# A change to a kernel

A Trainium2 kernel in raw Bass for eight cores. Each change is traced through the code before it is run; then its result is given, and at the end why.

## The inputs

From the reference program:

~~~python
kernel_name = 'mk_seq_postln_d1_jaxref_2048_bd54ba'
def setup_inputs(seed: int = 0):
    np.random.seed(seed)
    _w = jnp.asarray
    def _L0_attn_setup():
        import jax, jax.numpy as jnp
        import numpy as np
        B, T, D = (4, 2048, 2048)
        HS, NH, NG = (128, 16, 4)
        R = NH // NG
        key = jax.random.key(seed)
        ks = jax.random.split(key, 8)
        s = 0.02
        return {'x': jax.random.normal(ks[0], (B, T, D), dtype=jnp.float32), 'WQ': jax.random.normal(ks[1], (HS * NH, D), dtype=jnp.float32) * s, 'bQ': jax.random.normal(ks[2], (HS * NH,), dtype=jnp.float32) * s, 'WK': jax.random.normal(ks[3], (HS * NG, D), dtype=jnp.float32) * s, 'bK': jax.random.normal(ks[4], (HS * NG,), dtype=jnp.float32) * s, 'WV': jax.random.normal(ks[5], (HS * NG, D), dtype=jnp.float32) * s, 'bV': jax.random.normal(ks[6], (HS * NG,), dtype=jnp.float32) * s, 'proj': jax.random.normal(ks[7], (HS * NH, D), dtype=jnp.float32) * s}
    _L0_attn_in = _L0_attn_setup()
    def _L0_ffn_setup():
        import jax, jax.numpy as jnp
        import numpy as np
        HIDDEN = 2048
        INTER = 5632
        B, S = (2, 2048)
        def _ternary(key, shape):
            return jax.random.randint(key, shape, -1, 2).astype(jnp.float32)
        key = jax.random.key(seed)
        ks = jax.random.split(key, 7)
        x = jax.random.normal(ks[0], (B, S, HIDDEN), dtype=jnp.float32)
        gate_w = _ternary(ks[1], (INTER, HIDDEN))
        up_w = _ternary(ks[2], (INTER, HIDDEN))
        down_w = _ternary(ks[3], (HIDDEN, INTER))
        gate_s = jax.random.uniform(ks[4], (INTER,), minval=0.01, maxval=0.1, dtype=jnp.float32)
        up_s = jax.random.uniform(ks[5], (INTER,), minval=0.01, maxval=0.1, dtype=jnp.float32)
        down_s = jax.random.uniform(ks[6], (HIDDEN,), minval=0.01, maxval=0.1, dtype=jnp.float32)
        return {'x': x, 'gate_w': gate_w, 'up_w': up_w, 'down_w': down_w, 'gate_s': gate_s, 'up_s': up_s, 'down_s': down_s}
    _L0_ffn_in = _L0_ffn_setup()
    _d = {
        "L0_attn_x": _L0_attn_in["x"],
        "L0_attn_WQ": _L0_attn_in["WQ"],
        "L0_attn_bQ": _L0_attn_in["bQ"],
        "L0_attn_WK": _L0_attn_in["WK"],
        "L0_attn_bK": _L0_attn_in["bK"],
        "L0_attn_WV": _L0_attn_in["WV"],
        "L0_attn_bV": _L0_attn_in["bV"],
        "L0_attn_proj": _L0_attn_in["proj"],
        "L0_ffn_gate_w": _L0_ffn_in["gate_w"],
        "L0_ffn_up_w": _L0_ffn_in["up_w"],
        "L0_ffn_down_w": _L0_ffn_in["down_w"],
        "L0_ffn_gate_s": _L0_ffn_in["gate_s"],
        "L0_ffn_up_s": _L0_ffn_in["up_s"],
        "L0_ffn_down_s": _L0_ffn_in["down_s"],
    }
    _x0 = _d["L0_attn_x"]
    _d["L0_attn_x"] = jax.random.normal(jax.random.fold_in(jax.random.key(seed), 1), (2, 4096, 2048), dtype=_x0.dtype)
    del _x0
    return _d
~~~

## The kernel

This version passes the check below. Parts that the changes do not touch are left out, as marked.

~~~python
import math
import numpy as np
import ml_dtypes
import concourse.bass as bass
import concourse.mybir as mybir
from concourse.bass_utils import run_bass_kernel_spmd
F32 = mybir.dt.float32
BF16 = mybir.dt.bfloat16
AF = mybir.ActivationFunctionType
OP = mybir.AluOpType
AX = mybir.AxisListType
D = 2048
CT = 16
DQ = 512
T = 4096
NQ = 1024
NT = 8
IT = 44
EPS = 1e-5
RSQ = math.sqrt(128.0)
NEG = -1.0e30
BASE = 16512
KB = 1024
class Prog:
    def __init__(self, nc):
        self.nc = nc
        self.sems = {}
        self.cnt = {}
        self.q = {"sync": [], "gpsimd": [], "scalar": [], "tensor": [], "vector": []}
        self.own = {"tensor": "pe", "vector": "ve", "scalar": "se", "gpsimd": "ge"}
    def sem(self, name):
        if name not in self.sems:
            self.sems[name] = self.nc.alloc_semaphore(name)
            self.cnt[name] = 0
        return name
    def op(self, eng, fn, waits=(), inc=True):
        name = self.sem(self.own[eng]) if inc else None
        self.q[eng].append((fn, [w for w in waits if w is not None], name, 1))
        if not inc:
            return None
        self.cnt[name] += 1
        return (name, self.cnt[name])
    def pe(self, fn, waits=(), inc=False):
        return self.op("tensor", fn, waits, inc)
    def ve(self, fn, waits=(), inc=True):
        return self.op("vector", fn, waits, inc)
    def se(self, fn, waits=(), inc=True):
        return self.op("scalar", fn, waits, inc)
    def dma(self, eng, fn, sem, waits=()):
        name = self.sem(sem)
        self.q[eng].append((fn, [w for w in waits if w is not None], name, 16))
        self.cnt[name] += 16
        return (name, self.cnt[name])
    def wait(self, eng, waits):
        self.q[eng].append((None, [w for w in waits if w is not None], None, 0))
    def emit(self):
        with self.nc.Block() as blk:
            for eng, items in self.q.items():
                def body(e, items=items):
                    seen = {}
                    for fn, waits, name, k in items:
                        for s, v in waits:
                            if seen.get(s, 0) < v:
                                e.wait_ge(self.sems[s], v)
                                seen[s] = v
                        if fn is not None:
                            ins = fn(e)
                            if name is not None:
                                ins.then_inc(self.sems[name], k)
# ... lines 70 to 72 left out
def build_program():
    nc = bass.Bass("TRN2", target_bir_lowering=False)
    def din(name, shape, dt=F32):
        return nc.dram_tensor(name, shape, dt, kind="ExternalInput").ap()
    xT = din("xT", [NT, 128, CT, 512])
    xq = din("xq", [NT, 128, D])
    wkd = din("wkd", [128, CT, DQ])
    wvd = din("wvd", [128, CT, DQ])
    wqd = din("wqd", [CT, 128, 4, DQ])
    prd = din("prd", [4, 4, 128, 4, 512])
# ... lines 83 to 93 left out
    outd = nc.dram_tensor("outd", [NQ, D], F32, kind="ExternalOutput").ap()
    x1fd = nc.dram_tensor("x1fd", [NQ, D], F32, kind="Internal").ap()
    out_r = outd.rearrange("(q p) o -> q p o", p=128)
    x1f_r = x1fd.rearrange("(q p) o -> q p o", p=128)
    x1f_c = x1fd.rearrange("(q p) o -> p q o", p=128)
    def sb(name, shape, dt, kb):
        return nc.alloc_sbuf_tensor_at(name, [128] + shape, dt, offset=BASE + int(kb * KB))
    KV = [80, 88, 96, 104, 112, 120, 24, 16]
    kT = [sb("kT%d" % j, [4, 512], BF16, KV[j]) for j in range(NT)]
    vv = [sb("vv%d" % j, [4, 512], BF16, KV[j] + 4) for j in range(NT)]
    wk = sb("wk", [CT, DQ], BF16, 0)
    wv = sb("wv", [CT, DQ], BF16, 64)
    wqs = sb("wqs", [CT, DQ], BF16, 152)
    xown = sb("xown", [CT, 512], BF16, 16)
    xown4 = sb("xown4", [CT, 128], BF16, 192)
    xch = [sb("xch0", [CT, 512], BF16, 32), sb("xch1", [CT, 512], BF16, 48)]
    stg = [sb("stg%d" % i, [4, 512], F32, 168 + 8 * i) for i in range(3)]
    pjs = sb("pjs", [4, D], BF16, 128)
    qT = sb("qT", [4, NQ], BF16, 144)
    qn = [sb("qn0", [DQ], BF16, 205), sb("qn1", [DQ], BF16, 196)]
    LSC = [sb("lsc0", [4, 512], F32, 32), sb("lsc1", [3, 512], F32, 40)]
    LPP = [sb("lpp0", [4, 512], BF16, 184), sb("lpp1", [3, 512], BF16, 188)]
    LZN = sb("lzn", [512], BF16, 46)
    USC = sb("usc_", [8, 512], F32, 152)
    UPP = sb("upp", [8, 512], BF16, 184)
    UZN = sb("uzn", [512], BF16, 78)
    x1b = sb("x1b", [D], BF16, 74)
    y1 = [sb("y10", [D], F32, 168), sb("y11", [D], F32, 176)]
    pt = [sb("pt%d" % i, [4, 128], BF16, 192 + i) for i in range(4)]
    zT = [sb("zT%d" % i, [4, 128], BF16, 196 + i) for i in range(4)]
    x1T = [sb("x1T0", [CT, 512], BF16, 0), sb("x1T1", [CT, 512], BF16, 16)]
    gu = [sb("gu%d" % i, [2, CT, 128], BF16, 32 + 8 * i) for i in range(4)]
# ... lines 126 to 130 left out
    dsb = [sb("dsb0", [512], F32, 200), sb("dsb1", [512], F32, 202)]
    bvb = sb("bvb", [DQ], F32, 200)
    bqb = sb("bqb", [DQ], F32, 202)
    msk = sb("msk", [512], BF16, 204)
    o = 206.0
    def small(name, shape, dt=F32, size=4):
        nonlocal o
        t = sb(name, shape, dt, o)
        o += -(-math.prod(shape) * size // 32) * 32 / KB
        return t
# ... lines 141 to 149 left out
    rec = small("rec", [NT])
    st = small("st", [2, 4, 6])
    mv = small("mv", [2, 2])
    ve_ = small("vpe", [2])
    lnv = small("lnv", [2])
    rstd = small("rstd", [2])
# ... lines 156 to 159 left out
    bank = [nc.alloc_psum_tensor("pb%d" % i, [128, 512], F32) for i in range(8)]
    bankb = [b[:].bitcast(BF16) for b in bank]
    P = Prog(nc)
    bf = [None] * 8
    t_wk, t_wv = [None] * CT, [None] * CT
    t_x = [[None] * CT for _ in range(NT)]
    def load_piece(dst, src, lo, hi, sem, table, waits=()):
        tk = P.dma("gpsimd", lambda e: e.dma_start(out=dst[:, lo:hi, :], in_=src[:, lo:hi, :]),
                   sem, waits)
        for ct in range(lo, hi):
            table[ct] = tk
    def load_x(j, waits):
        for p in range(4):
            load_piece(xch[j % 2], xT[j], 4 * p, 4 * p + 4, "x%d_%d" % (j % 2, p), t_x[j],
                       waits if p == 0 else ())
    cuts0 = [0, 1, 2, 4, 6, 8, 10, 12, 14, 16]
    for p, (lo, hi) in enumerate(zip(cuts0, cuts0[1:])):
        load_piece(wk, wkd, lo, hi, "wk%d" % p, t_wk)
        load_piece(xch[0], xT[0], lo, hi, "xa%d" % p, t_x[0])
        load_piece(wv, wvd, lo, hi, "wv%d" % p, t_wv)
    load_x(1, [t_x[0][10]])
    t_c = {}
    def const(nm, dst, src, waits=()):
        t_c[nm] = P.dma("sync", lambda e: e.dma_start(out=dst, in_=src), "c_" + nm, waits)
    const("bkc", bkc[:], bkd)
    const("bq16", bq16[:], bqd, [t_x[0][4]])
    for nm, dst, src in (("idb", idb[:], idbd), ("msk", msk[:], mskd), ("gsc", gsc[:], gsd),
                         ("usc", usc[:], usd), ("bvb", bvb[:], bvr.broadcast_to([128, DQ]))):
        const(nm, dst, src)
    const("bqr", stg[0][:], bqr.unsqueeze(0).broadcast_to([128, 4, DQ]), [t_x[1][15]])
    t_bqc = P.ve(lambda e: e.tensor_reduce(bqc[:], bq16[:], axis=AX.X, op=OP.add), [t_c["bq16"]])
    t_stg = [None, None, None]
    t_wq, t_pj = [None] * CT, [None] * 16
    fold_q = []
    def stage(src, table, i, dst, b, gate=None):
        tl = P.dma("sync", lambda e: e.dma_start(out=stg[b][:], in_=src), "stg%d" % b,
                   [t_stg[b], gate])
        fold_q.append((b, tl, table, i, dst))
    def fold():
        b, tl, table, i, dst = fold_q.pop(0)
        t1 = P.ve(lambda e: e.tensor_add(stg[b][:, 0:2, :], stg[b][:, 0:2, :], stg[b][:, 2:4, :]),
                  [tl])
        t_stg[b] = table[i] = P.ve(
            lambda e: e.tensor_add(dst, stg[b][:, 0, :], stg[b][:, 1, :]), [t1])
    n_wq = n_pj = 0
    def stage_wq(gate=None):
        nonlocal n_wq
        i = n_wq
        n_wq += 1
        stage(wqd[i], t_wq, i, wqs[:, i, :], (i + 1) % 3, gate)
    def stage_pj():
        nonlocal n_pj
        i = n_pj
        n_pj += 1
        g, c = i // 4, i % 4
        stage(prd[g, c], t_pj, i, pjs[:, g, c * 512:(c + 1) * 512], i % 2)
    def folds_wq(n):
        for _ in range(n):
            fold()
            if n_wq < CT:
                stage_wq()
    def folds_pj(n):
        for _ in range(n):
            fold()
            if n_pj < 16:
                stage_pj()
    t_kT = [[None] * 4 for _ in range(NT)]
    t_vv = [None] * 32
    t_own = [None] * 5
    t_qT = [None] * NT
    t_kv = [None] * NT
    def evac_k(j, dq, bk, tm):
        t_kT[j][dq] = bf[bk] = P.se(lambda e: e.activation(
            out=kT[j][:, dq, :], in_=bank[bk][:], func=AF.Identity,
            bias=bkc[:, dq:dq + 1]), [tm, t_c["bkc"]])
    def evac_v(j, sv, bk, tm):
        t_vv[j * 4 + sv] = bf[bk] = P.ve(lambda e: e.tensor_add(
            vv[j][:, sv, :], bank[bk][:], bvb[:]), [tm, t_c["bvb"]])
    def mm_k(j, dq, ct, bk, waits, inc):
        return P.pe(lambda e: e.matmul(
            bank[bk][:], wk[:, ct, dq * 128:(dq + 1) * 128], xch[j % 2][:, ct, :],
            start=(ct == 0), stop=(ct == CT - 1)), waits, inc)
    def mm_v(j, sv, ct, bk, waits, inc):
        return P.pe(lambda e: e.matmul(
            bank[bk][:], xch[j % 2][:, ct, sv * 128:(sv + 1) * 128], wv[:, ct, :],
            start=(ct == 0), stop=(ct == CT - 1)), waits, inc)
    def k_group(j, dq, bk):
        for ct in range(CT):
            tm = mm_k(j, dq, ct, bk, [t_x[j][ct], bf[bk] if ct == 0 else None], ct == CT - 1)
        evac_k(j, dq, bk, tm)
    def v_group(j, sv, bk):
        for ct in range(CT):
            tm = mm_v(j, sv, ct, bk, [t_wv[ct], bf[bk] if ct == 0 else None], ct == CT - 1)
        evac_v(j, sv, bk, tm)
        t_kv[j] = tm
    def k_outer(j):
        for ct in range(CT):
            for dq in range(4):
                tm = mm_k(j, dq, ct, dq, [t_x[j][ct], bf[dq] if ct == 0 else None], ct == CT - 1)
                if ct == CT - 1:
                    evac_k(j, dq, dq, tm)
    def own_copy(j):
        dst = xown[:, :, j * 128:(j + 1) * 128] if j < 4 else xown4[:]
        t_own[j] = P.ve(lambda e: e.tensor_copy(dst, xch[j % 2][:, :, 0:128]),
                        [t_x[j][ct] for ct in range(CT)])
    def kv_first():
        for ct in range(CT):
            last = ct == CT - 1
            for dq in range(4):
                tm = mm_k(0, dq, ct, dq, [t_wk[ct], t_x[0][ct]], last)
                if last:
                    evac_k(0, dq, dq, tm)
            for sv in range(4):
                tm = mm_v(0, sv, ct, 4 + sv, [t_wv[ct]], last)
                if last:
                    evac_v(0, sv, 4 + sv, tm)
        t_kv[0] = tm
        own_copy(0)
    def q_batch():
        for ct in range(CT):
            for dq in range(4):
                tm = P.pe(lambda e, ct=ct, dq=dq: e.matmul(
                    bank[dq][:], wqs[:, ct, dq * 128:(dq + 1) * 128], xown[:, ct, :],
                    start=(ct == 0), stop=(ct == CT - 1)),
                    [t_wq[ct], t_own[3], bf[dq]] if ct == 0 else [t_wq[ct]], ct == CT - 1)
                if ct == CT - 1:
                    t_qT[0] = bf[dq] = P.se(lambda e, dq=dq: e.activation(
                        out=qT[:, dq, 0:512], in_=bank[dq][:], func=AF.Identity,
                        bias=bqc[:, dq:dq + 1]), [tm, t_bqc])
        for i in range(1, 4):
            t_qT[i] = t_qT[0]
    t_qn = [None] * NT
    t_bqb = None
    def q_tile(i, bk):
        src = xown4[:] if i == 4 else xch[i % 2][:, :, 0:128]
        for ct in range(CT):
            tm = P.pe(lambda e, ct=ct: e.matmul(
                bank[bk][:], src[:, ct, :], wqs[:, ct, :],
                start=(ct == 0), stop=(ct == CT - 1)),
                [bf[bk], t_wq[CT - 1], t_own[4]] if ct == 0 else (), ct == CT - 1)
        if i > 4:
            t_kv[i] = tm
        t_qn[i] = bf[bk] = P.ve(lambda e: e.tensor_add(qn[i % 2][:], bank[bk][:], bqb[:]),
                                [tm, t_bqb, t_qT[i - 2]])
    def q_turn(i, bk):
        for dq in range(4):
            tm = P.pe(lambda e, dq=dq: e.transpose(
                bankb[bk][:, dq * 128:(dq + 1) * 128], qn[i % 2][:, dq * 128:(dq + 1) * 128],
                idb[:]), [bf[bk], t_qn[i], t_c["idb"]] if dq == 0 else (), dq == 3)
        t_qT[i] = bf[bk] = P.se(lambda e: e.activation(
            out=qT[:, :, i * 128:(i + 1) * 128],
            in_=bankb[bk][:, 0:512].rearrange("p (d t) -> p d t", d=4), func=AF.Copy), [tm])
    kv_first()
    stage_wq(t_x[1][15])
    stage_wq()
    for j in range(1, 7):
        load_x(j + 1, [t_kv[j - 1], t_own[j - 1] if j - 1 <= 4 else None])
        if j == 1:
            k_outer(j)
        else:
            for dq in range(4):
                k_group(j, dq, dq)
                if j == 6 and dq == 0:
                    q_turn(5, 6)
                    q_turn(4, 7)
        for sv in range(4):
            v_group(j, sv, 4 + sv)
        if j <= 4:
            own_copy(j)
        if j == 1:
            t = P.ve(lambda e: e.tensor_add(stg[0][:, 0:2, :], stg[0][:, 0:2, :], stg[0][:, 2:4, :]),
                     [t_c["bqr"]])
            t_bqb = t_stg[0] = P.ve(
                lambda e: e.tensor_add(bqb[:], stg[0][:, 0, :], stg[0][:, 1, :]), [t])
            stage_wq()
        if j < 5:
            folds_wq([0, 3, 4, 4, 5][j])
        if j == 4:
            stage_pj()
            stage_pj()
        if j == 5:
            q_batch()
            q_tile(5, 4)
            q_tile(4, 5)
            folds_pj(4)
        if j == 6:
            folds_pj(4)
    order = [3, 2, 1, 0, 7, 6, 5, 4]
    place = {i: m for m, i in enumerate(order)}
    S_BANKS, T_BANKS, Z_BANK, PJ_BANKS = [2, 3], [4, 5], 6, [7, 6]
    ns = nt = npj = npt = 0
    t_sc = {}
    t_pp = {}
    t_zn_free = None
    t_pt = [None] * 4
    t_zT = [None] * 4
    t_zTr = [None] * NT
    t_exp = [None] * NT
    t_z = [None] * NT
    t_zn = [None] * NT
    t_x1b = [None] * NT
    t_xb_free = None
    t_st1 = [None] * NT
    t_xq = [None] * NT
    t_x1T = [None] * NT
    t_stat = [None] * NT
    t_norm = [None] * NT
    t_n = [None] * NT
    def sc_of(i):
        return (USC, "u") if i > 3 else (LSC[(3 - i) % 2], (3 - i) % 2)
    def pp_of(i):
        return (UPP, "u") if i > 3 else (LPP[(3 - i) % 2], (3 - i) % 2)
    def load_xq(m):
        i = order[m]
        t_xq[i] = P.dma("sync", lambda e: e.dma_start(out=y1[m % 2][:], in_=xq[i]), "xq%d" % (m % 2),
                        [t_st1[order[m - 2]], t_x1b[order[m - 2]]] if m >= 2 else t_stg[0:2])
    def scores(i):
        nonlocal ns
        b = place[i] % 2
        buf, key = sc_of(i)
        for c in range(i, -1, -1):
            bk = S_BANKS[ns % 2]
            ns += 1
            for dq in range(4):
                tm = P.pe(lambda e, c=c, dq=dq, bk=bk: e.matmul(
                    bank[bk][:], qT[:, dq, i * 128:(i + 1) * 128], kT[c][:, dq, :],
                    start=(dq == 0), stop=(dq == 3 and c < i)),
                    [bf[bk], t_qT[i], t_kT[c][3]] if dq == 0 else (), dq == 3 and c < i)
            if c == i:
                tm = P.pe(lambda e, bk=bk: e.matmul(
                    bank[bk][:], idb[:], msk[:], start=False, stop=True), [t_c["msk"], t_c["idb"]], True)
            tv = bf[bk] = P.ve(lambda e, c=c, bk=bk: e.tensor_scalar(
                out=buf[:, i - c, :], in0=bank[bk][:], scalar1=1.0, scalar2=None,
                op0=OP.mult, op1=OP.max, accum_out=mx[:, b, c:c + 1]), [tm, t_sc.get(key)])
        tn = P.ve(lambda e: e.tensor_reduce(
            nmx[:, i:i + 1], mx[:, b, 0:i + 1], axis=AX.X, op=OP.max, negate=True), [tv])
        pb, pkey = pp_of(i)
        n = i + 1
        cuts = [(0, (n + 1) // 2, 0), ((n + 1) // 2, n, 1)] if n > 2 else [(0, n, 0)]
        te = []
        for lo, hi, h in cuts:
            te.append(P.se(lambda e, lo=lo, hi=hi, h=h: e.activation(
                out=pb[:, lo:hi, :], in_=buf[:, lo:hi, :], func=AF.Exp,
                bias=nmx[:, i:i + 1], scale=1.0, accum_out=sm[:, i, h:h + 1]), [tn, t_pp.get(pkey)]))
        t_sc[key] = te[-1]
        t_exp[i] = [te[0] if p < cuts[0][1] else te[-1] for p in range(n)]
    def turn_p(i, c):
        nonlocal nt, npt
        pb, pkey = pp_of(i)
        bk = T_BANKS[nt % 2]
        nt += 1
        r = npt % 4
        npt += 1
        for j in range(4):
            tm = P.pe(lambda e, j=j: e.transpose(
                bankb[bk][:, j * 128:(j + 1) * 128], pb[:, i - c, j * 128:(j + 1) * 128], idb[:]),
                [bf[bk], t_exp[i][i - c]] if j == 0 else (), j == 3)
        t_pp[pkey] = tm
        tv = bf[bk] = P.se(lambda e: e.activation(
            out=pt[r][:].rearrange("p j t -> p (j t)"), in_=bankb[bk][:, 0:512], func=AF.Copy),
            [tm, t_pt[r]])
        return r, tv
    def values(i, hooks=None):
        hooks = hooks or {}
        cs = list(range(i, -1, -1))
        ready = {}
        for m in range(len(cs) + 2):
            if m < len(cs):
                ready[m] = turn_p(i, cs[m])
            if m >= 2:
                c = cs[m - 2]
                r, tv = ready[m - 2]
                for j in range(4):
                    first, last = m == 2 and j == 0, m == len(cs) + 1 and j == 3
                    tm = P.pe(lambda e, c=c, r=r, j=j, first=first, last=last: e.matmul(
                        bank[Z_BANK][:], pt[r][:, j, :], vv[c][:, j, :],
                        start=first, stop=last),
                        [tv, t_vv[c * 4 + 3], bf[Z_BANK] if first else None] if j == 0 else (), j == 3)
                t_pt[r] = tm
            if m in hooks:
                hooks[m]()
        t_z[i] = tm
        zn = UZN if i > 3 else LZN
        t_zn[i] = bf[Z_BANK] = P.ve(lambda e: e.tensor_copy(zn[:], bank[Z_BANK][:]),
                                    [tm, t_zn_free])
    def turn_z(i):
        nonlocal nt, t_zn_free
        zn = UZN if i > 3 else LZN
        bk = T_BANKS[nt % 2]
        nt += 1
        for d in range(4):
            tm = P.pe(lambda e, d=d: e.transpose(
                bankb[bk][:, d * 128:(d + 1) * 128], zn[:, d * 128:(d + 1) * 128], idb[:]),
                [bf[bk], t_zn[i]] if d == 0 else (), d == 3)
        t_zn_free = tm
        t_zTr[i] = bf[bk] = P.ve(lambda e: e.tensor_copy(
            zT[i % 4][:].rearrange("p d t -> p (d t)"), bankb[bk][:, 0:512]), [tm, t_zT[i % 4]])
    def project(i):
        nonlocal npj
        b = place[i] % 2
        if i > 1:
            t1 = P.ve(lambda e: e.tensor_scalar(
                out=rec[:, i:i + 1], in0=sm[:, i, 0:1], scalar1=sm[:, i, 1:2], scalar2=RSQ,
                op0=OP.add, op1=OP.mult), [t_exp[i][-1]])
        else:
            t1 = P.ve(lambda e: e.tensor_scalar(
                out=rec[:, i:i + 1], in0=sm[:, i, 0:1], scalar1=RSQ, scalar2=None,
                op0=OP.mult), [t_exp[i][-1]])
        t_rec = P.ve(lambda e: e.reciprocal(rec[:, i:i + 1], rec[:, i:i + 1]), [t1])
        for c in range(4):
            pb = PJ_BANKS[npj % 2]
            npj += 1
            for d in range(4):
                tm = P.pe(lambda e, c=c, d=d, pb=pb: e.matmul(
                    bank[pb][:], zT[i % 4][:, d, :], pjs[:, d, c * 512:(c + 1) * 512],
                    start=(d == 0), stop=(d == 3)),
                    [bf[pb], t_zTr[i], t_pj[15]] if d == 0 else (), d == 3)
            ty = bf[pb] = P.ve(lambda e, c=c, pb=pb: e.scalar_tensor_tensor(
                out=y1[b][:, c * 512:(c + 1) * 512], in0=bank[pb][:], scalar=rec[:, i:i + 1],
                in1=y1[b][:, c * 512:(c + 1) * 512], op0=OP.mult, op1=OP.add),
                [tm, t_rec, t_xq[i]])
            ts = P.ve(lambda e, c=c: e.bn_stats(out=st[:, b, c, :], in_=y1[b][:, c * 512:(c + 1) * 512]),
                      [ty])
        t_zT[i % 4] = tm
        t1 = P.ve(lambda e: e.bn_aggr(out=mv[:, b, :], in_=st[:, b].rearrange("p a s -> p (a s)")), [ts])
        t_stat[i] = P.ve(lambda e: e.tensor_scalar(
            out=ve_[:, b:b + 1], in0=mv[:, b, 1:2], scalar1=float(EPS), scalar2=None, op0=OP.add), [t1])
    def norm_a(i):
        b = place[i] % 2
        t1 = P.se(lambda e: e.activation(out=lnv[:, b:b + 1], in_=ve_[:, b:b + 1], func=AF.Ln), [t_stat[i]])
        t1 = P.se(lambda e: e.activation(out=rstd[:, b:b + 1], in_=lnv[:, b:b + 1], func=AF.Exp,
                                         scale=-0.5), [t1])
        t_n[i] = P.ve(lambda e: e.tensor_scalar(
            out=y1[b][:], in0=y1[b][:], scalar1=mv[:, b, 0:1], scalar2=rstd[:, b:b + 1],
            op0=OP.subtract, op1=OP.mult), [t1])
        t_st1[i] = P.dma("sync", lambda e: e.dma_start(out=x1f_r[i], in_=y1[b][:]), "x1f%d" % b, [t_n[i]])
    def norm_b(i):
        m, b = place[i], place[i] % 2
        t_x1b[i] = P.se(lambda e: e.activation(out=x1b[:], in_=y1[b][:], func=AF.Copy),
                        [t_n[i], t_xb_free])
        if m + 2 < NT:
            load_xq(m + 2)
    def turn_x1(i):
        nonlocal nt, t_xb_free
        for h in range(2):
            bk = T_BANKS[nt % 2]
            nt += 1
            for d in range(8):
                tm = P.pe(lambda e, d=d, h=h, bk=bk: e.transpose(
                    bankb[bk][:, d * 128:(d + 1) * 128],
                    x1b[:, (h * 8 + d) * 128:(h * 8 + d + 1) * 128], idb[:]),
                    [bf[bk], t_x1b[i]] if d == 0 else (), d == 7)
            src = bankb[bk].rearrange("p (d t) -> p d t", d=8)
            dst = x1T[i // 4][:, h * 8:h * 8 + 8, (i % 4) * 128:(i % 4 + 1) * 128]
            if h == 0:
                ta = bf[bk] = P.se(lambda e, dst=dst, src=src: e.activation(
                    out=dst, in_=src, func=AF.Copy), [tm])
            else:
                tb = bf[bk] = P.ve(lambda e, dst=dst, src=src: e.tensor_copy(dst, src), [tm])
        t_xb_free = tm
        t_x1T[i] = [ta, tb]
# ... lines 521 to 527 left out
    def load_gu(it, waits=()):
        nonlocal ngu
        s = ngu % 4
        ngu += 1
        gu_at[it] = (s, P.dma("gpsimd", lambda e: e.dma_start(out=gu[s][:], in_=gud[it]),
                              "gu%d" % s, list(waits) + [t_gu_free[s]]))
    def half(it, tch, w, bk, more=()):
        s, tg = gu_at[it]
        xw = [t for i in range(4 * tch, 4 * tch + 4) for t in t_x1T[i]]
        for ct in range(CT):
            tm = P.pe(lambda e, ct=ct: e.matmul(
                bank[bk][:], gu[s][:, w, ct, :], x1T[tch][:, ct, :],
                start=(ct == 0), stop=(ct == CT - 1)),
                [tg, bf[bk]] + xw if ct == 0 else (), ct == CT - 1)
        t_gu_free[s] = tm
        return tm
    def unit(it, tch, gb, ub, more=(), between=None):
        nonlocal nu
        s = nu % 2
        nu += 1
        tm = half(it, tch, 0, gb)
        ta = bf[gb] = P.se(lambda e: e.activation(
            out=sil[s][:], in_=bank[gb][:], func=AF.Silu, scale=gsc[:, it:it + 1]),
            [tm, t_sil[s], t_c["gsc"], *more])
        if between is not None:
            between()
        tm = half(it, tch, 1, ub)
        t_h[it][tch] = bf[ub] = t_sil[s] = P.ve(lambda e: e.scalar_tensor_tensor(
            out=hT[tch][:, it, :], in0=bank[ub][:], scalar=usc[:, it:it + 1],
            in1=sil[s][:], op0=OP.mult, op1=OP.mult), [tm, ta, t_c["usc"], *more])
    q_tile(6, 7)
    k_group(7, 0, 0)
    folds_pj(1)
    q_turn(6, 5)
    scores(3)
    k_group(7, 1, 1)
    folds_pj(1)
    k_group(7, 2, 0)
    values(3)
    folds_pj(1)
    scores(2)
    turn_z(3)
    k_group(7, 3, 1)
    folds_pj(1)
    q_tile(7, 7)
    values(2)
    scores(1)
    turn_z(2)
    q_turn(7, 5)
    v_group(7, 0, 0)
    folds_pj(1)
    values(1)
    scores(0)
    turn_z(1)
    v_group(7, 1, 1)
    folds_pj(1)
    v_group(7, 2, 0)
    folds_pj(1)
    values(0)
    v_group(7, 3, 1)
    folds_pj(1)
    turn_z(0)
    load_xq(0)
    load_xq(1)
    FIRST = 6
    for it in range(4):
        load_gu(it, [t_z[0], t_zn_free, t_kv[7]] if it == 0 else ())
    u_more = [t_vv[31], t_qn[7]]
    scores(7)
    project(3)
    values(7, {4: lambda: norm_a(3), 7: lambda: norm_b(3)})
    project(2)
    scores(6)
    turn_x1(3)
    turn_z(7)
    values(6, {3: lambda: norm_a(2), 6: lambda: norm_b(2)})
    project(1)
    scores(5)
    turn_x1(2)
    turn_z(6)
    values(5, {3: lambda: norm_a(1), 5: lambda: norm_b(1)})
    project(0)
    scores(4)
    turn_x1(1)
    turn_z(5)
    values(4, {3: lambda: norm_a(0), 5: lambda: norm_b(0)})
    project(7)
    turn_x1(0)
    turn_z(4)
    unit(0, 0, 0, 1, u_more, lambda: (norm_a(7), norm_b(7)))
    load_gu(4)
    project(6)
    unit(1, 0, 0, 1, u_more, lambda: (norm_a(6),))
    load_gu(5)
    turn_x1(7)
    norm_b(6)
    project(5)
    unit(2, 0, 0, 1, u_more, lambda: (norm_a(5),))
    turn_x1(6)
    norm_b(5)
    project(4)
    unit(3, 0, 0, 1, u_more, lambda: (norm_a(4),))
    turn_x1(5)
    norm_b(4)
    unit(4, 0, 0, 1, u_more)
    unit(5, 0, 0, 1, u_more)
    turn_x1(4)
    att_end = [w for i in range(NT) for w in t_x1T[i]] + [t_st1[4], t_st1[5]]
    ring = [0, 1, 2, 3, 4, 5, 6, 7]
    nr = 0
    seq = [(2, 1), (3, 1), (4, 1), (5, 1)]
    again = [0, 1]
    for it in range(FIRST, IT):
        seq += [(it, 1), (it, 0)]
        if it in (12, 20):
            seq.append(((it - 12) // 8, 1))
    loads = [s[0] for n, s in enumerate(seq) if n >= 4 and s[1] == 1]
    t_dT = [None] * 44
    t_dT_free = [None] * 44
    def load_dT(s, waits):
        t_dT[s] = P.dma("gpsimd", lambda e: e.dma_start(out=dT[s % 8][:], in_=dnd[s // 11, s % 11]),
                        "dT%d" % (s % 8), waits)
    left = {}
    for it, h in seq:
        left[it] = left.get(it, 0) + 1
    for n, (it, h) in enumerate(seq):
# ... lines 654 to 674 left out
        def mm(tt, it, waits, inc):
            s = ch * 11 + it // 4
            return P.pe(lambda e: e.matmul(
                bank[tt][:], hT[tt // 4][:, it, (tt % 4) * 128:(tt % 4 + 1) * 128], dT[s % 8][:, it % 4, :],
                start=(it == 0), stop=(it == IT - 1)), waits, inc)
        cut = 40 if ch < 3 else 12
        tm = None
        for it in range(cut):
# ... lines 683 to 736 left out
    for ch in range(4):
        down(ch)
    P.wait("sync", [t_out[-1]])
    P.emit()
    return nc
def rows(c):
    b, cc = c // 4, c % 4
    return b, (np.arange(NT)[:, None] * 512 + cc * 128 + np.arange(128)[None, :]).reshape(-1)
# ... lines 745 to 748 left out
    def arr(a):
        return np.asarray(a, f32)
    def con(a):
        return np.ascontiguousarray(a)
# ... lines 753 to 756 left out
    wqd = con(WQ.reshape(4, DQ, CT, 128).transpose(2, 3, 0, 1))
    prd = con(proj.reshape(4, 4, 128, 4, 512).transpose(1, 3, 2, 0, 4))
# ... lines 759 to 792 left out
~~~

## The check

Each version is built for the chip and then run in the instruction-level simulator with its race detector on. The run must end, and the outputs must be finite and agree with the reference within bounds. A version can fail by a data race, a semaphore race, a deadlock, NaN or inf, wrong values, a read of memory that it has not written, or a refusal by the build. The simulator fills memory that was never written with NaN and refuses most reads of bytes that still belong to an earlier tile.

## Change 1, to the kernel above

~~~diff
--- before.py
+++ after.py
@@ -105,12 +105,12 @@
     wv = sb("wv", [CT, DQ], BF16, 64)
     wqs = sb("wqs", [CT, DQ], BF16, 152)
     xown = sb("xown", [CT, 512], BF16, 16)
-    xown4 = sb("xown4", [CT, 128], BF16, 192)
+    xown4 = [sb("xown4", [CT, 128], BF16, 192), sb("xown5", [CT, 128], BF16, 196)]
     xch = [sb("xch0", [CT, 512], BF16, 32), sb("xch1", [CT, 512], BF16, 48)]
     stg = [sb("stg%d" % i, [4, 512], F32, 168 + 8 * i) for i in range(3)]
     pjs = sb("pjs", [4, D], BF16, 128)
     qT = sb("qT", [4, NQ], BF16, 144)
-    qn = [sb("qn0", [DQ], BF16, 205), sb("qn1", [DQ], BF16, 196)]
+    qn = sb("qn", [DQ], BF16, 205)
     LSC = [sb("lsc0", [4, 512], F32, 32), sb("lsc1", [3, 512], F32, 40)]
     LPP = [sb("lpp0", [4, 512], BF16, 184), sb("lpp1", [3, 512], BF16, 188)]
     LZN = sb("lzn", [512], BF16, 46)
@@ -118,7 +118,7 @@
     UPP = sb("upp", [8, 512], BF16, 184)
     UZN = sb("uzn", [512], BF16, 78)
     x1b = sb("x1b", [D], BF16, 74)
-    y1 = [sb("y10", [D], F32, 168), sb("y11", [D], F32, 176)]
+    y1 = [sb("y1%d" % i, [D], F32, kb) for i, kb in enumerate((168, 176, 152, 160))]
     pt = [sb("pt%d" % i, [4, 128], BF16, 192 + i) for i in range(4)]
     zT = [sb("zT%d" % i, [4, 128], BF16, 196 + i) for i in range(4)]
     x1T = [sb("x1T0", [CT, 512], BF16, 0), sb("x1T1", [CT, 512], BF16, 16)]
@@ -177,7 +177,7 @@
         load_piece(wk, wkd, lo, hi, "wk%d" % p, t_wk)
         load_piece(xch[0], xT[0], lo, hi, "xa%d" % p, t_x[0])
         load_piece(wv, wvd, lo, hi, "wv%d" % p, t_wv)
-    load_x(1, [t_x[0][10]])
+    load_x(1, [t_x[0][12]])
     t_c = {}
     def const(nm, dst, src, waits=()):
         t_c[nm] = P.dma("sync", lambda e: e.dma_start(out=dst, in_=src), "c_" + nm, waits)
@@ -212,12 +212,14 @@
         i = n_pj
         n_pj += 1
         g, c = i // 4, i % 4
-        stage(prd[g, c], t_pj, i, pjs[:, g, c * 512:(c + 1) * 512], i % 2)
+        stage(prd[g, c], t_pj, i, pjs[:, g, c * 512:(c + 1) * 512], (i + 2) % 3 if i < 9 else (i + 1) % 2)
     def folds_wq(n):
         for _ in range(n):
             fold()
             if n_wq < CT:
                 stage_wq()
+            else:
+                stage_pj()
     def folds_pj(n):
         for _ in range(n):
             fold()
@@ -225,7 +227,7 @@
                 stage_pj()
     t_kT = [[None] * 4 for _ in range(NT)]
     t_vv = [None] * 32
-    t_own = [None] * 5
+    t_own = [None] * 6
     t_qT = [None] * NT
     t_kv = [None] * NT
     def evac_k(j, dq, bk, tm):
@@ -259,7 +261,7 @@
                 if ct == CT - 1:
                     evac_k(j, dq, dq, tm)
     def own_copy(j):
-        dst = xown[:, :, j * 128:(j + 1) * 128] if j < 4 else xown4[:]
+        dst = xown[:, :, j * 128:(j + 1) * 128] if j < 4 else xown4[j - 4][:]
         t_own[j] = P.ve(lambda e: e.tensor_copy(dst, xch[j % 2][:, :, 0:128]),
                         [t_x[j][ct] for ct in range(CT)])
     def kv_first():
@@ -289,23 +291,26 @@
         for i in range(1, 4):
             t_qT[i] = t_qT[0]
     t_qn = [None] * NT
+    t_qn_free = None
     t_bqb = None
     def q_tile(i, bk):
-        src = xown4[:] if i == 4 else xch[i % 2][:, :, 0:128]
+        src = xown4[i - 4][:] if i < 6 else xch[i % 2][:, :, 0:128]
         for ct in range(CT):
             tm = P.pe(lambda e, ct=ct: e.matmul(
                 bank[bk][:], src[:, ct, :], wqs[:, ct, :],
                 start=(ct == 0), stop=(ct == CT - 1)),
-                [bf[bk], t_wq[CT - 1], t_own[4]] if ct == 0 else (), ct == CT - 1)
-        if i > 4:
+                [bf[bk], t_wq[CT - 1], t_own[5]] if ct == 0 else (), ct == CT - 1)
+        if i > 5:
             t_kv[i] = tm
-        t_qn[i] = bf[bk] = P.ve(lambda e: e.tensor_add(qn[i % 2][:], bank[bk][:], bqb[:]),
-                                [tm, t_bqb, t_qT[i - 2]])
+        t_qn[i] = bf[bk] = P.ve(lambda e: e.tensor_add(qn[:], bank[bk][:], bqb[:]),
+                                [tm, t_bqb, t_qn_free])
     def q_turn(i, bk):
+        nonlocal t_qn_free
         for dq in range(4):
             tm = P.pe(lambda e, dq=dq: e.transpose(
-                bankb[bk][:, dq * 128:(dq + 1) * 128], qn[i % 2][:, dq * 128:(dq + 1) * 128],
+                bankb[bk][:, dq * 128:(dq + 1) * 128], qn[:, dq * 128:(dq + 1) * 128],
                 idb[:]), [bf[bk], t_qn[i], t_c["idb"]] if dq == 0 else (), dq == 3)
+        t_qn_free = tm
         t_qT[i] = bf[bk] = P.se(lambda e: e.activation(
             out=qT[:, :, i * 128:(i + 1) * 128],
             in_=bankb[bk][:, 0:512].rearrange("p (d t) -> p d t", d=4), func=AF.Copy), [tm])
@@ -313,7 +318,7 @@
     stage_wq(t_x[1][15])
     stage_wq()
     for j in range(1, 7):
-        load_x(j + 1, [t_kv[j - 1], t_own[j - 1] if j - 1 <= 4 else None])
+        load_x(j + 1, [t_kv[j - 1], t_own[j - 1]])
         if j == 1:
             k_outer(j)
         else:
@@ -321,10 +326,14 @@
                 k_group(j, dq, dq)
                 if j == 6 and dq == 0:
                     q_turn(5, 6)
+                    q_tile(4, 4)
+                if j == 6 and dq == 1:
                     q_turn(4, 7)
+        if j == 6:
+            folds_pj(2)
         for sv in range(4):
             v_group(j, sv, 4 + sv)
-        if j <= 4:
+        if j <= 5:
             own_copy(j)
         if j == 1:
             t = P.ve(lambda e: e.tensor_add(stg[0][:, 0:2, :], stg[0][:, 0:2, :], stg[0][:, 2:4, :]),
@@ -334,20 +343,17 @@
             stage_wq()
         if j < 5:
             folds_wq([0, 3, 4, 4, 5][j])
-        if j == 4:
-            stage_pj()
-            stage_pj()
         if j == 5:
+            folds_pj(3)
             q_batch()
-            q_tile(5, 4)
-            q_tile(4, 5)
-            folds_pj(4)
+            q_tile(5, 5)
+            folds_pj(3)
         if j == 6:
-            folds_pj(4)
+            folds_pj(2)
     order = [3, 2, 1, 0, 7, 6, 5, 4]
     place = {i: m for m, i in enumerate(order)}
-    S_BANKS, T_BANKS, Z_BANK, PJ_BANKS = [2, 3], [4, 5], 6, [7, 6]
-    ns = nt = npj = npt = 0
+    S_BANKS, T_BANKS, Z_BANK = [2, 3], [4, 5, 7], 6
+    ns = nt = npt = 0
     t_sc = {}
     t_pp = {}
     t_zn_free = None
@@ -355,6 +361,7 @@
     t_zT = [None] * 4
     t_zTr = [None] * NT
     t_exp = [None] * NT
+    t_nm = [None] * NT
     t_z = [None] * NT
     t_zn = [None] * NT
     t_x1b = [None] * NT
@@ -363,16 +370,19 @@
     t_xq = [None] * NT
     t_x1T = [None] * NT
     t_stat = [None] * NT
+    t_rec = [None] * NT
     t_norm = [None] * NT
     t_n = [None] * NT
     def sc_of(i):
         return (USC, "u") if i > 3 else (LSC[(3 - i) % 2], (3 - i) % 2)
     def pp_of(i):
         return (UPP, "u") if i > 3 else (LPP[(3 - i) % 2], (3 - i) % 2)
+    buf1 = [0, 1, 0, 1, 0, 1, 2, 3]
     def load_xq(m):
-        i = order[m]
-        t_xq[i] = P.dma("sync", lambda e: e.dma_start(out=y1[m % 2][:], in_=xq[i]), "xq%d" % (m % 2),
-                        [t_st1[order[m - 2]], t_x1b[order[m - 2]]] if m >= 2 else t_stg[0:2])
+        i, b = order[m], buf1[m]
+        w = [t_st1[order[m - 2]], t_x1b[order[m - 2]]] if 2 <= m < 6 else ([t_stg[b]] if m < 2 else [t_exp[4][-1]])
+        t_xq[i] = P.dma("sync", lambda e: e.dma_start(out=y1[b][:], in_=xq[i]), "xq%d" % b,
+                        [t for t in w if t is not None])
     def scores(i):
         nonlocal ns
         b = place[i] % 2
@@ -393,7 +403,11 @@
                 op0=OP.mult, op1=OP.max, accum_out=mx[:, b, c:c + 1]), [tm, t_sc.get(key)])
         tn = P.ve(lambda e: e.tensor_reduce(
             nmx[:, i:i + 1], mx[:, b, 0:i + 1], axis=AX.X, op=OP.max, negate=True), [tv])
+        t_nm[i] = tn
+    def softmax(i):
+        buf, key = sc_of(i)
         pb, pkey = pp_of(i)
+        tn = t_nm[i]
         n = i + 1
         cuts = [(0, (n + 1) // 2, 0), ((n + 1) // 2, n, 1)] if n > 2 else [(0, n, 0)]
         te = []
@@ -406,7 +420,7 @@
     def turn_p(i, c):
         nonlocal nt, npt
         pb, pkey = pp_of(i)
-        bk = T_BANKS[nt % 2]
+        bk = T_BANKS[nt % 3]
         nt += 1
         r = npt % 4
         npt += 1
@@ -445,7 +459,7 @@
     def turn_z(i):
         nonlocal nt, t_zn_free
         zn = UZN if i > 3 else LZN
-        bk = T_BANKS[nt % 2]
+        bk = T_BANKS[nt % 3]
         nt += 1
         for d in range(4):
             tm = P.pe(lambda e, d=d: e.transpose(
@@ -454,9 +468,7 @@
         t_zn_free = tm
         t_zTr[i] = bf[bk] = P.ve(lambda e: e.tensor_copy(
             zT[i % 4][:].rearrange("p d t -> p (d t)"), bankb[bk][:, 0:512]), [tm, t_zT[i % 4]])
-    def project(i):
-        nonlocal npj
-        b = place[i] % 2
+    def reciprocal(i):
         if i > 1:
             t1 = P.ve(lambda e: e.tensor_scalar(
                 out=rec[:, i:i + 1], in0=sm[:, i, 0:1], scalar1=sm[:, i, 1:2], scalar2=RSQ,
@@ -465,44 +477,48 @@
             t1 = P.ve(lambda e: e.tensor_scalar(
                 out=rec[:, i:i + 1], in0=sm[:, i, 0:1], scalar1=RSQ, scalar2=None,
                 op0=OP.mult), [t_exp[i][-1]])
-        t_rec = P.ve(lambda e: e.reciprocal(rec[:, i:i + 1], rec[:, i:i + 1]), [t1])
-        for c in range(4):
-            pb = PJ_BANKS[npj % 2]
-            npj += 1
-            for d in range(4):
-                tm = P.pe(lambda e, c=c, d=d, pb=pb: e.matmul(
-                    bank[pb][:], zT[i % 4][:, d, :], pjs[:, d, c * 512:(c + 1) * 512],
-                    start=(d == 0), stop=(d == 3)),
-                    [bf[pb], t_zTr[i], t_pj[15]] if d == 0 else (), d == 3)
-            ty = bf[pb] = P.ve(lambda e, c=c, pb=pb: e.scalar_tensor_tensor(
-                out=y1[b][:, c * 512:(c + 1) * 512], in0=bank[pb][:], scalar=rec[:, i:i + 1],
-                in1=y1[b][:, c * 512:(c + 1) * 512], op0=OP.mult, op1=OP.add),
-                [tm, t_rec, t_xq[i]])
-            ts = P.ve(lambda e, c=c: e.bn_stats(out=st[:, b, c, :], in_=y1[b][:, c * 512:(c + 1) * 512]),
-                      [ty])
+        t_rec[i] = P.ve(lambda e: e.reciprocal(rec[:, i:i + 1], rec[:, i:i + 1]), [t1])
+    def project(i, c, pb):
+        b, h = buf1[place[i]], place[i] % 2
+        if c == 0:
+            reciprocal(i)
+        for d in range(4):
+            tm = P.pe(lambda e, d=d: e.matmul(
+                bank[pb][:], zT[i % 4][:, d, :], pjs[:, d, c * 512:(c + 1) * 512],
+                start=(d == 0), stop=(d == 3)),
+                [bf[pb], t_zTr[i], t_pj[15]] if d == 0 else (), d == 3)
+        ty = bf[pb] = P.ve(lambda e: e.scalar_tensor_tensor(
+            out=y1[b][:, c * 512:(c + 1) * 512], in0=bank[pb][:], scalar=rec[:, i:i + 1],
+            in1=y1[b][:, c * 512:(c + 1) * 512], op0=OP.mult, op1=OP.add),
+            [tm, t_rec[i], t_xq[i]])
+        ts = P.ve(lambda e: e.bn_stats(out=st[:, h, c, :], in_=y1[b][:, c * 512:(c + 1) * 512]),
+                  [ty])
         t_zT[i % 4] = tm
-        t1 = P.ve(lambda e: e.bn_aggr(out=mv[:, b, :], in_=st[:, b].rearrange("p a s -> p (a s)")), [ts])
-        t_stat[i] = P.ve(lambda e: e.tensor_scalar(
-            out=ve_[:, b:b + 1], in0=mv[:, b, 1:2], scalar1=float(EPS), scalar2=None, op0=OP.add), [t1])
+        if c == 3:
+            t1 = P.ve(lambda e: e.bn_aggr(out=mv[:, h, :], in_=st[:, h].rearrange("p a s -> p (a s)")),
+                      [ts])
+            t_stat[i] = P.ve(lambda e: e.tensor_scalar(
+                out=ve_[:, h:h + 1], in0=mv[:, h, 1:2], scalar1=float(EPS), scalar2=None, op0=OP.add),
+                [t1])
     def norm_a(i):
-        b = place[i] % 2
-        t1 = P.se(lambda e: e.activation(out=lnv[:, b:b + 1], in_=ve_[:, b:b + 1], func=AF.Ln), [t_stat[i]])
-        t1 = P.se(lambda e: e.activation(out=rstd[:, b:b + 1], in_=lnv[:, b:b + 1], func=AF.Exp,
+        b, h = buf1[place[i]], place[i] % 2
+        t1 = P.se(lambda e: e.activation(out=lnv[:, h:h + 1], in_=ve_[:, h:h + 1], func=AF.Ln), [t_stat[i]])
+        t1 = P.se(lambda e: e.activation(out=rstd[:, h:h + 1], in_=lnv[:, h:h + 1], func=AF.Exp,
                                          scale=-0.5), [t1])
         t_n[i] = P.ve(lambda e: e.tensor_scalar(
-            out=y1[b][:], in0=y1[b][:], scalar1=mv[:, b, 0:1], scalar2=rstd[:, b:b + 1],
+            out=y1[b][:], in0=y1[b][:], scalar1=mv[:, h, 0:1], scalar2=rstd[:, h:h + 1],
             op0=OP.subtract, op1=OP.mult), [t1])
         t_st1[i] = P.dma("sync", lambda e: e.dma_start(out=x1f_r[i], in_=y1[b][:]), "x1f%d" % b, [t_n[i]])
     def norm_b(i):
-        m, b = place[i], place[i] % 2
+        m, b = place[i], buf1[place[i]]
         t_x1b[i] = P.se(lambda e: e.activation(out=x1b[:], in_=y1[b][:], func=AF.Copy),
                         [t_n[i], t_xb_free])
-        if m + 2 < NT:
+        if m + 2 < 6:
             load_xq(m + 2)
     def turn_x1(i):
         nonlocal nt, t_xb_free
         for h in range(2):
-            bk = T_BANKS[nt % 2]
+            bk = T_BANKS[nt % 3]
             nt += 1
             for d in range(8):
                 tm = P.pe(lambda e, d=d, h=h, bk=bk: e.transpose(
@@ -541,7 +557,7 @@
                 [tg, bf[bk]] + xw if ct == 0 else (), ct == CT - 1)
         t_gu_free[s] = tm
         return tm
-    def unit(it, tch, gb, ub, more=(), between=None):
+    def unit(it, tch, gb, ub, more=(), between=()):
         nonlocal nu
         s = nu % 2
         nu += 1
@@ -549,90 +565,94 @@
         ta = bf[gb] = P.se(lambda e: e.activation(
             out=sil[s][:], in_=bank[gb][:], func=AF.Silu, scale=gsc[:, it:it + 1]),
             [tm, t_sil[s], t_c["gsc"], *more])
-        if between is not None:
-            between()
+        for fn in between:
+            fn()
         tm = half(it, tch, 1, ub)
         t_h[it][tch] = bf[ub] = t_sil[s] = P.ve(lambda e: e.scalar_tensor_tensor(
             out=hT[tch][:, it, :], in0=bank[ub][:], scalar=usc[:, it:it + 1],
             in1=sil[s][:], op0=OP.mult, op1=OP.mult), [tm, ta, t_c["usc"], *more])
-    q_tile(6, 7)
+    q_tile(6, 1)
     k_group(7, 0, 0)
-    folds_pj(1)
     q_turn(6, 5)
     scores(3)
+    softmax(3)
+    folds_pj(2)
     k_group(7, 1, 1)
-    folds_pj(1)
     k_group(7, 2, 0)
     values(3)
+    scores(2)
+    softmax(2)
     folds_pj(1)
-    scores(2)
     turn_z(3)
     k_group(7, 3, 1)
-    folds_pj(1)
-    q_tile(7, 7)
+    q_tile(7, 0)
     values(2)
     scores(1)
+    softmax(1)
+    folds_pj(1)
     turn_z(2)
     q_turn(7, 5)
-    v_group(7, 0, 0)
-    folds_pj(1)
+    v_group(7, 0, 1)
     values(1)
     scores(0)
+    softmax(0)
+    folds_pj(1)
     turn_z(1)
-    v_group(7, 1, 1)
+    v_group(7, 1, 0)
     folds_pj(1)
-    v_group(7, 2, 0)
-    folds_pj(1)
-    values(0)
-    v_group(7, 3, 1)
-    folds_pj(1)
-    turn_z(0)
+    v_group(7, 2, 1)
     load_xq(0)
     load_xq(1)
+    values(0)
+    v_group(7, 3, 0)
+    turn_z(0)
     FIRST = 6
     for it in range(4):
         load_gu(it, [t_z[0], t_zn_free, t_kv[7]] if it == 0 else ())
     u_more = [t_vv[31], t_qn[7]]
-    scores(7)
-    project(3)
-    values(7, {4: lambda: norm_a(3), 7: lambda: norm_b(3)})
-    project(2)
-    scores(6)
-    turn_x1(3)
-    turn_z(7)
-    values(6, {3: lambda: norm_a(2), 6: lambda: norm_b(2)})
-    project(1)
-    scores(5)
-    turn_x1(2)
-    turn_z(6)
-    values(5, {3: lambda: norm_a(1), 5: lambda: norm_b(1)})
-    project(0)
-    scores(4)
-    turn_x1(1)
-    turn_z(5)
-    values(4, {3: lambda: norm_a(0), 5: lambda: norm_b(0)})
-    project(7)
+    def part(i, c, pb):
+        return lambda: project(i, c, pb)
+    prev = None
+    for i, lo in ((7, 3), (6, 2), (5, 1), (4, 0)):
+        scores(i)
+        if prev is not None:
+            turn_x1(lo + 1)
+        softmax(i)
+        if prev is not None:
+            turn_z(prev)
+        project(lo, 0, 0)
+        project(lo, 1, 1)
+        values(i, {1: part(lo, 2, 0), 2: part(lo, 3, 1), i - 1: lambda lo=lo: norm_a(lo),
+                   i + 1: lambda lo=lo: norm_b(lo)})
+        prev = i
+    load_xq(6)
+    load_xq(7)
+    project(7, 0, 0)
+    project(7, 1, 1)
     turn_x1(0)
+    project(7, 2, 7)
+    project(7, 3, 6)
     turn_z(4)
-    unit(0, 0, 0, 1, u_more, lambda: (norm_a(7), norm_b(7)))
+    unit(0, 0, 0, 1, u_more, [lambda: norm_a(7)])
+    norm_b(7)
     load_gu(4)
-    project(6)
-    unit(1, 0, 0, 1, u_more, lambda: (norm_a(6),))
+    project(6, 0, 7)
+    project(6, 1, 6)
+    unit(1, 0, 0, 1, u_more, [part(6, 2, 7), part(6, 3, 6), lambda: turn_x1(7), lambda: norm_a(6)])
+    norm_b(6)
     load_gu(5)
-    turn_x1(7)
-    norm_b(6)
-    project(5)
-    unit(2, 0, 0, 1, u_more, lambda: (norm_a(5),))
-    turn_x1(6)
+    project(5, 0, 7)
+    project(5, 1, 6)
+    unit(2, 0, 0, 1, u_more, [part(5, 2, 7), part(5, 3, 6), lambda: turn_x1(6), lambda: norm_a(5)])
     norm_b(5)
-    project(4)
-    unit(3, 0, 0, 1, u_more, lambda: (norm_a(4),))
-    turn_x1(5)
+    project(4, 0, 7)
+    project(4, 1, 6)
+    unit(3, 0, 0, 1, u_more, [part(4, 2, 7), part(4, 3, 6), lambda: turn_x1(5), lambda: norm_a(4)])
     norm_b(4)
     unit(4, 0, 0, 1, u_more)
+    turn_x1(4)
     unit(5, 0, 0, 1, u_more)
-    turn_x1(4)
-    att_end = [w for i in range(NT) for w in t_x1T[i]] + [t_st1[4], t_st1[5]]
+    att_end = [w for i in range(NT) for w in t_x1T[i]] + [t_st1[i] for i in (7, 6, 5, 4)]
     ring = [0, 1, 2, 3, 4, 5, 6, 7]
     nr = 0
     seq = [(2, 1), (3, 1), (4, 1), (5, 1)]
~~~

### Trace

1. The diff in order.
   - `xown4` becomes a pair at 192 and 196 KB. `qn` becomes one buffer at 205 KB. `y1` gains slots at 152 and 160 KB.
   - `load_x(1)` waits on `t_x[0][12]`.
   - `stage_pj` picks slot `(i + 2) % 3 if i < 9 else (i + 1) % 2`. `folds_wq` stages pj pieces once the wq pieces run out.
   - `own_copy` also takes j=5. `q_tile` reads both own copies, and `t_qn_free` guards `qn`.
   - The j loop moves q_tile(4) and redistributes the folds.
   - `T_BANKS` grows to [4,5,7]. `scores` is split into `scores` and `softmax`. `buf1` maps `y1` slots.
   - `project` goes chunk by chunk with given banks. `between` becomes a list. The tail is reordered and `att_end` widened.

2. Own copies. `xown5` covers 196–200 KB, where `zT` later lives. `own_copy(5)` runs on VectorE with waits on all pieces of x5, and `q_tile` waits on `t_own[5]`, whose `ve` count also covers copy 4. `load_x(7)` into xch1 waits on `t_kv[5]` and `t_own[5]`. `zT` is written only after later PE work whose tickets follow q_tile(5). Closed.

3. Single `qn`. q_tile(5) writes it; q_turn(5,6) in j=6 reads it and sets `t_qn_free`; q_tile(4,4) then waits on that ticket. q_turn(4,7) follows k_group(6,1). Tiles 6 and 7 alternate the same way. Does q_tile(4) deadlock against v_group(6,0) on bank 4? `bf[4]` is then `t_qn[4]`, which needs no later PE work. No cycle.

4. Staging count. Two wq pieces are staged after `kv_first`, a third in j=1, so three are outstanding before the first fold. The wq folds are 3+4+4+5 = 16, each followed by one stage: 13 wq pieces, then pj0, pj1, pj2. So three pieces are still outstanding when the pj folds begin.

5. Slots, first trips. wq15 uses (16)%3=1. pj0 uses 2, pj1 uses 0, pj2 uses 1. A stage made right after fold n takes the slot that fold n freed, as items n and n+3 agree modulo 3. This holds through pj8: pj6→2, pj7→0, pj8→1.

6. Slots from pj9 on. Is the depth cut from three to two when the ring becomes two slots? `folds_pj` is unchanged: `fold()` then `if n_pj < 16: stage_pj()`. In j=5, `folds_pj(3)` folds pj0–2 and stages pj3–5; the second `folds_pj(3)` folds pj3–5 and stages pj6–8. In j=6, `folds_pj(2)` folds pj6 and at once stages pj9 in slot (9+1)%2 = 0. pj7 sits in slot 0 and has not been folded.

7. What does pj9 wait for? `stage` uses `[t_stg[b], gate]` with `t_stg[0]` as recorded at that point. The last recorded fold of slot 0 is pj4's; pj7's comes on the next loop trip. pj7's own load waited on the same pj4 ticket. So pj9's DMA into `stg[0]` has no wait on pj7's load or on its fold.

8. Could another wait on the sync queue close it? pj8 comes just before and waits on `t_stg[1]`, the fold of pj5. The next item is pj9, with a ticket already met. Nothing on sync waits for fold pj7. On VectorE that fold stands behind the add of q_tile(4), which needs q_turn(5) and a 16-matmul tile on PE. The Trainium skill's DMA page says that neither the same queue nor the same engine orders two DMAs; completion waits do. So the write of pj9 is unordered with pj7's load and with the VectorE reads and in-place write of fold pj7.

9. The fault repeats. After fold pj7, pj10 goes to slot 1 while pj8 is there unfolded, guarded only by pj5's fold. After fold pj8, pj11 goes to slot 0 over pj9. The last pieces behave alike up to pj15. Values in `pjs` would then also be wrong, since an overwritten piece is folded as its successor.

10. Semaphore side. pj7 and pj9 both increment `stg0`, and fold pj7 waits for pj7's total. If both loads are in flight, pj9's partial increments can help to meet that wait. This is a second face of the same fault; the missing order with the fold's accesses exists on any schedule.

11. Slot 2 against `LPP` at 184–191 KB. The last user is pj6, folded in j=6. `softmax(3)` waits on `t_nm[3]`, a later `ve` count. Closed.

12. `y1`. The folds after j=6 number 2+1+1+1+1 = 6, which completes sixteen in all, so `load_xq(0)` and `load_xq(1)` see the last `t_stg`. Slots 2 and 3 overlay `USC`; `load_xq(6)` and `load_xq(7)` wait on `t_exp[4][-1]`, the last read of it. Closed.

13. Banks. `turn_p`, `turn_z`, `turn_x1`, `project` and `q_turn` all wait on `bf` and set it, bank 7 included. The explicit banks 0, 1, 6 and 7 in `project` do the same, and values(4) has released bank 6 through `t_zn[4]`'s copy before project(7,3,6). Closed.

14. Statistics. `st`, `mv`, `ve_` and `rstd` are indexed by `h`, the parity. norm_a(7) is issued before project(5,3), whose writes follow `t_n[7]` on VectorE, and that op waited for ScalarE. `rec` has a ticket per tile. Closed.

15. Forecast. The two-slot ring runs with three loads outstanding, so pj9's DMA overwrites `stg[0]` under pj7. That is certain from the printed lines and is met in j=6, ahead of any output comparison. A data race on `stg` is the likeliest report; the shared `stg0` semaphore and wrong projection weights are lesser candidates.

Verdict before the run: it fails with a data race (chance of passing: 3 in 100).

### Result

The version failed with a data race.

~~~text
RaceCondition: Single-core race (core 0)
WRITE(stg0_67) without proper synchronization with prior op WRITE(stg0_67) that updates stg0 to 128, but this WRITE only waited on stg0 >= 112. Both are SDMA packets (numbered per (queue, engine) ring, over the whole run, in the order their producers registered them): prior is packets on HWDGE queue of SP (qSPDynamicHW) engines 0,1,2,3,4,5,6,7,8,9,10,11,12,13,14,15 (#31 on engine 0); current is packets on HWDGE queue of SP (qSPDynamicHW) engines 0,1,2,3,4,5,6,7,8,9,10,11,12,13,14,15 (#33 on engine 0): same ring (engine 0), but no packet from #31 up to (not including) #33 carries DMB or WB, and [cut]
Prior Instruction I-195 :  SP DMACopy out=[dt.float32@stg0_67_set:[[2048, 128], [1, 2048]]] in=[dt.float32@prd_set+1835008:[[2048, 128], [1, 2048]]] queue=qSPDynamicHW mode=Copy oob_is_err=True cce_op=AluOpType.bypass single_packet=False ant_dge_precooked=True  update:S[stg0]+=16
Current Instruction I-198 :  SP DMACopy out=[dt.float32@stg0_67_set:[[2048, 128], [1, 2048]]] in=[dt.float32@prd_set+2359296:[[2048, 128], [1, 2048]]] queue=qSPDynamicHW mode=Copy oob_is_err=True cce_op=AluOpType.bypass single_packet=False ant_dge_precooked=True  update:S[stg0]+=16
~~~

## Trying a fix

Steps 6 and 7 found it: source offsets 1835008 and 2359296 are pieces 7 and 9 of `prd`; 112 is pj4's total, 128 pj7's (message cut). Repair: `folds_pj` must skip staging after fold pj6, keeping slot 2 free for `LPP`; this also cures later pieces.

~~~diff
--- before.py
+++ after.py
@@ -224,5 +224,5 @@
         for _ in range(n):
             fold()
-            if n_pj < 16:
+            if n_pj < 16 and len(fold_q) < (3 if n_pj < 9 else 2):
                 stage_pj()
     t_kT = [[None] * 4 for _ in range(NT)]
~~~

After fold pj6, two entries remain and nothing is staged. Fold pj7 then stages pj9 in slot 0, fold pj8 stages pj10 in slot 1, and so on until fold pj13 stages pj15. Each `t_stg` ticket now names the latest fold of its slot. All sixteen folds still precede `load_xq(0)`. The remaining risk is a fault in the reordered tail that the first report hid, or one in left-out buffer placements. Chance of passing: 89 in 100.

The patched version passed the check.

The pass confirms that no load now enters a slot with an unfolded piece: from pj9 on each waits for its slot's newest fold. The patch cures the fault and gives up only the third outstanding load from that point, which two slots cannot hold. The wider order of the tail passed with it. The patched version was not run on a chip.

## Why change 1 failed

The rule comes from the code: `stage` waits only on `[t_stg[b], gate]`, the last recorded fold of slot `b`, and `gate` is `None` for every piece of `prd`. With no other wait to order it, such a load is therefore safe only if the fold of the slot's newest load was recorded before `stage` reads that ticket.

Before the change, the wq folds drained before the two `stage_pj()` calls, so with two loads outstanding `i % 2` always named the slot just folded.

A chip would be exposed too: the Trainium skill's DMA page says that one queue does not hold a later DMA's write until an earlier DMA's write has landed, and no wait holds pj9 until pj7's fold has read the slot, so pj9 may replace pj7 first (not run).

The trace in hindsight. The forecast of a data race was right, by the real cause; steps 6 and 7 decided it. Step 8's "Nothing on sync waits for fold pj7" holds only as far as pj10: pj11, later on that queue, does wait for that fold. The recount of step 4 holds: 3+4+4+5 = 16 wq folds stage 13 wq pieces, then pj0 to pj2; the pj folds number 6+4+6 = 16.

Step 9's later overwrites and step 10's early filling of the `stg0` count follow from the code, but the message reports neither; it shows two unordered writes that both update `stg0`. The patched version has neither fault, since each load waits for its slot's newest fold. Step 9's wrong `pjs` values were never observed.

The pass leaves the closures of steps 2, 3 and 11 to 14 unchallenged in the simulator.

To carry over. When a staging ring changes its number of slots midway, list the outstanding loads at the switch and check that each new load waits, through the slot's ticket or another wait, for the fold of the slot's newest load, since a stored ticket may name an older fold.
